# A change to a kernel

A Trainium2 kernel in Tile for eight cores. Each change is traced through the code before it is run; then its result is given, and at the end why.

## The inputs

From the reference program:

~~~python
kernel_name = 'mk_cond_seq_d1_seqx_r4_0dc797'
~~~

The reference program's inputs, by name, type and shape, before any split over the cores:

~~~text
x: bfloat16 [32, 64, 288]
cond_1152: bfloat16 [32, 288]
L0_cond_w_adaln: bfloat16 [288, 1728]
L0_cond_b_adaln: bfloat16 [1728]
L0_cond_w_qkv: bfloat16 [288, 864]
L0_cond_b_qkv: bfloat16 [864]
L0_cond_w_proj: bfloat16 [288, 288]
L0_cond_b_proj: bfloat16 [288]
L0_cond_w_gate: bfloat16 [288, 4]
L0_cond_w1: bfloat16 [4, 288, 1152]
L0_cond_b1: bfloat16 [4, 1152]
L0_cond_w2: bfloat16 [4, 1152, 288]
L0_cond_b2: bfloat16 [4, 288]
~~~

## The kernel

This version passes the check below. Lines that stand in the diff are not repeated here, as marked.

~~~python
import concourse.bass as bass
import concourse.tile as tile
from concourse import mybir
from concourse.kernels.custom_comms.operand import get_peer_info
from concourse.libnrt import ArmIdentity
from concourse.masks import make_identity
F32 = mybir.dt.float32
BF16 = mybir.dt.bfloat16
ALU = mybir.AluOpType
ACTF = mybir.ActivationFunctionType
AX = mybir.AxisListType
ENG = mybir.EngineType
C = 288
KC = 96
NH = 16
HD = 18
NE = 4
H = 1152
NCH = H // 128
EPS = 1e-6
def input_shard_spec():
    return {
        "x": (("core_a", "core_b", "hbm"), None, None),
        "cond_1152": (("core_a", "core_b", "hbm"), None),
    }
def free_ap(ap, dims):
    return bass.AP(ap.tensor, ap.offset, [list(ap.ap[0])] + [list(d) for d in dims])
def rows(k):
    return KC + 1 if k == 2 else KC
def kernel(tc: tile.TileContext, ins: dict, outs: list) -> None:
    nc = tc.nc
    x_d, cond_d = ins["x"], ins["cond_1152"]
    wa_d, ba_d = ins["L0_cond_w_adaln"], ins["L0_cond_b_adaln"]
    wq_d, bq_d = ins["L0_cond_w_qkv"], ins["L0_cond_b_qkv"]
    wp_d, bp_d = ins["L0_cond_w_proj"], ins["L0_cond_b_proj"]
    wg_d = ins["L0_cond_w_gate"]
    w1_d, b1_d = ins["L0_cond_w1"], ins["L0_cond_b1"]
    w2_d, b2_d = ins["L0_cond_w2"], ins["L0_cond_b2"]
    out = outs[0]
    groups = [list(range(8))]
    TT = range(2)
    def split(ap):
        return ap.rearrange("(k p) n -> p k n", p=KC)
    with (
# ... lines 45 to 52 stand in the diff
        x_sb = cp.tile([128, 2, C], BF16, name="x_sb")
        nc.sync.dma_start(
            out=x_sb[:],
            in_=x_d.rearrange("b n c -> (b n) c").rearrange("(t p) c -> p t c", p=128),
        )
        wa = cp.tile([KC + 1, 3, 6 * C], BF16, name="wa")
        wq = cp.tile([KC + 1, 3, 3 * C], BF16, name="wq")
        wp = cp.tile([KC + 1, 3, C], BF16, name="wp")
        wg = cp.tile([128, 3, NE], BF16, name="wg")
        b2 = cp.tile([128, C], BF16, name="b2")
        b1r = cp.tile([NE * NCH, 128], BF16, name="b1r")
        w1 = [cp.tile([128, 2, H], BF16, name=f"w1_{e}") for e in range(NE)]
        w1r = cp.tile([128, NE, 2, 128], BF16, name="w1r")
        w1s = cp.tile([128, 128], BF16, name="w1s")
        w2 = [cp.tile([128, NCH, C], BF16, name=f"w2_{e}") for e in range(NE)]
        nc.sync.dma_start(out=wa[0:KC, :, 0 : 2 * C], in_=split(wa_d[:, 0 : 2 * C]))
        nc.scalar.dma_start(out=wq[0:KC], in_=split(wq_d[:, :]))
        nc.sync.dma_start(out=wa[KC : KC + 1, 2, :], in_=ba_d[:].unsqueeze(0))
        nc.sync.dma_start(out=wq[KC : KC + 1, 2, :], in_=bq_d[:].unsqueeze(0))
        nc.sync.dma_start(out=wa[0:KC, :, 2 * C : 6 * C], in_=split(wa_d[:, 2 * C : 6 * C]))
        nc.sync.dma_start(out=wp[0:KC], in_=split(wp_d[:, :]))
        nc.sync.dma_start(out=wp[KC : KC + 1, 2, :], in_=bp_d[:].unsqueeze(0))
        warm = cp.tile([128, 128], BF16, name="warm")
        nc.vector.memset(warm[:], 0.0)
        ident = cp.tile([128, 128], BF16, name="ident")
        make_identity(nc, ident[:])
        nhalf = cp.tile([128, 1], F32, name="nhalf")
        nc.gpsimd.memset(nhalf[:], -0.5)
        hT = cp.tile([KC + 1, 3, 256], BF16, name="hT")
        oT = cp.tile([KC + 1, 3, 256], BF16, name="oT")
        nT = cp.tile([128, 3, 256], BF16, name="nT")
        sT = cp.tile([KC + 1, 3, 4], BF16, name="sT")
        for z in (sT, hT, oT):
            nc.vector.memset(z[KC : KC + 1, 2, :], 1.0)
        vaug = cp.tile([128, 4, NH, HD + 1], BF16, name="vaug")
        nc.gpsimd.memset(vaug[:, :, :, HD : HD + 1], 1.0)
        nc.vector.memset(wg[:], 0.0)
        nc.vector.memset(b2[:], 0.0)
        cwp = [cp.tile([128, 128], BF16, name=f"cwp{t}") for t in TT]
        l8 = [cp.tile([128, 8], F32, name=f"l8_{t}") for t in TT]
        for t in TT:
            nc.vector.memset(cwp[t][:], 0.0)
            nc.vector.memset(l8[t][:], -3e38)
        for e in range(NE):
            nc.sync.dma_start(out=w1[e][:], in_=w1_d[e, 0:256, :].rearrange("(k p) n -> p k n", p=128))
            if e == 0:
                for i in range(4):
                    for jj in range(2):
                        c0 = jj * 512 + i * 128
                        nc.sync.dma_start(
                            out=w1r[32 * i : 32 * i + 32, :, jj, :],
                            in_=w1_d[:, 256:288, c0 : c0 + 128].rearrange("e r c -> r e c"),
                        )
                for f in range(NE):
                    nc.sync.dma_start(out=w1s[32 * f : 32 * f + 32, :], in_=w1_d[f, 256:288, 1024:1152])
                nc.sync.dma_start(out=wg[:, 0:2, :], in_=wg_d[0:256, :].rearrange("(k p) n -> p k n", p=128))
                nc.sync.dma_start(out=wg[0:32, 2, :], in_=wg_d[256:288, :])
                nc.sync.dma_start(out=b1r[:], in_=b1_d.rearrange("e (j c) -> (e j) c", c=128))
                nc.sync.dma_start(out=b2[0:NE, :], in_=b2_d[:, :])
# ... lines 112 to 128 stand in the diff
                for cc in range(3):
                    for k in range(3):
                        nc.tensor.matmul(
                            ps[:, q, cc, :],
                            lhsT=wcol(q, cc, k),
                            rhs=sT[0 : rows(k), k, :],
                            start=(k == 0),
                            stop=(k == 2),
                        )
            sh = cp.tile([P, 3, 4], F32, name=name + "_sh")
            sc = cp.tile([P, 3, 4], F32, name=name + "_sc")
# ... lines 140 to 176 stand in the diff
                m[:],
                ps[:].rearrange("p k (b n) -> p k b n", b=2),
                sc[:, :, sl_].unsqueeze(3).broadcast_to([kc, 3, 2, 64]),
                op=ALU.mult,
            )
            nc.vector.tensor_tensor(
                dst[0:kc, :, t * 128 : (t + 1) * 128].rearrange("p k (b n) -> p k b n", b=2),
                m[:],
                sh[:, :, sl_].unsqueeze(3).broadcast_to([kc, 3, 2, 64]),
                op=ALU.add,
            )
        x1 = [cp.tile([128, C], F32, name=f"x1_{t}") for t in TT]
# ... lines 189 to 407 stand in the diff
                (octet(0), 0, 128),
                (octet(0), 128, 256),
                (octet(1), 0, 256),
                (octet(2), 0, 256),
                (octet(3), 0, 256),
                ([(e, 8, e, 0) for e in range(NE)], 0, 256),
            ]
            def hidden(group):
                units, c0, c1 = group
                n = c1 - c0
                slots = max(u[3] for u in units) + 1
                banks = [psS.tile([128, slots, n], F32, name=f"hps{i}", tag=f"s{i}") for i in range(4)]
                for e, j, i, s_ in units:
                    lhsT = w1s[32 * i : 32 * i + 32, :] if j == 8 else w1r[32 * i : 32 * i + 32, e, s_, :]
                    nc.tensor.matmul(
                        banks[i][:, s_, :], lhsT=lhsT, rhs=nT[32 * i : 32 * i + 32, 2, c0:c1],
# ... lines 424 to 431 stand in the diff
                            banks[i][:, s_, :], lhsT=w1[e][:, k, j * 128 : (j + 1) * 128], rhs=nT[:, k, c0:c1],
                            start=False, stop=(k == 1), skip_group_check=True,
                        )
                    g = e * NCH + j
# ... lines 436 to 447 stand in the diff
                units, c0, c1 = group
                if not (c0 <= 128 * t < c1):
                    return
                o0 = 128 * t - c0
                for e, j, i, s_ in sorted(units, key=lambda u: (u[2], u[3])):
                    left[t] -= 1
                    nc.tensor.matmul(
                        acc[t][:], lhsT=got[e, j][:, o0 : o0 + 128], rhs=w2[e][:, j, :],
                        start=False, stop=(left[t] == 0),
                    )
            def finish(t):
                tmp = wk.tile([128, C], F32, name="tmp", tag="tmp")
                nc.vector.tensor_tensor(tmp[:], acc[t][:], gm[t][:, 1], op=ALU.mult)
                nc.vector.tensor_tensor(res[t][:], tmp[:], x1[t][:], op=ALU.add)
            arms = {int(a.logical): a for a in (ArmIdentity(k, n=128) for k in range(128))}
            out_v = out.rearrange("b n c -> (b n) c").rearrange("(r t p) c -> p r t c", r=8, t=2)
            def send(t):
                for arm in tc.SwitchCoreId([ENG.Pool], n=128):
                    rank = arm.logical % 8
                    root = arms[arm.logical - rank]
                    if rank != 0:
                        peer = get_peer_info(arm.pa, root.pa)
                        cc.remote_dma(
                            every[t][:, rank, :],
                            res[t][:],
                            remote_sem=cc.sems[t],
                            pid=peer.peer_pid,
                            routing_id=peer.peer_routing_id,
                            dma_engine_mask=peer.peer_dma_mask,
                        )
                    else:
                        total = 0
                        for r in range(1, 8):
                            src = arms[arm.logical + r]
                            total += bin(get_peer_info(src.pa, arm.pa).peer_dma_mask).count("1")
                        if t == 0:
                            cc.wait_entry_barrier(synchronizes=[every[0][:], every[1][:]])
                        cc.wait_inc(cc.sems[t], total, acquire=[every[t][:]])
                nc.sync.dma_start(out=out_v[:, 1:8, t, :], in_=every[t][:, 1:8, :])
                nc.scalar.dma_start(out=out_v[:, 0, t, :], in_=res[t][:])
            def open_acc(t):
# ... lines 489 to 504 stand in the diff
                    expert_out(t, plan[n], got[n])
                finish(t)
                send(t)
~~~

## The check

Each version is built for the chip and then run in the instruction-level simulator with its race detector on. The run must end, and the outputs must be finite and agree with the reference within bounds. A version can fail by a data race, a semaphore race, a deadlock, NaN or inf, wrong values, a read of memory that it has not written, or a refusal by the build. The simulator fills memory that was never written with NaN and refuses most reads of bytes that still belong to an earlier tile. Tile gives a tile its slot at its first write; tiles of one tag take their slots in the order in which the code first writes them, while other ready work may be reordered; a deadlock over slots is found when the kernel is built. The race detector takes semaphore waits and drains, with what follows from them, as order. Queue order serves between TensorE's matmuls and transposes, except in the row-tile case below; on another engine it does not order a compute instruction's write after an earlier compute instruction's read, whatever the distance. It also counts as data races, when nothing orders them, two engines on one PSUM bank and 32-partition quadrant, reads included; two matmuls from different row tiles of one tiling mode into one bank and quadrant; and two Pool instructions in which different Q7 cores both read or both write the same 16 partitions, the cores being counted from each operand's start partition. A wait on an engine's compute instruction covers its earlier compute instructions. Most reads of SBUF or PSUM bytes last written under another tensor's name are refused, padding included.

## Change 1, to the kernel above

~~~diff
--- before.py
+++ after.py
@@ -45,8 +45,9 @@
         tc.sbuf_pool(name="const", bufs=1) as cp,
         tc.sbuf_pool(name="work", bufs=2) as wk,
         tc.sbuf_pool(name="hid", bufs=2) as hp,
-        tc.psum_pool(name="psA", bufs=4) as psA,
+        tc.psum_pool(name="psA", bufs=3) as psA,
         tc.psum_pool(name="psS", bufs=1) as psS,
+        tc.psum_pool(name="psW", bufs=1) as psW,
     ):
         cond = cp.tile([4, C], BF16, name="cond")
         nc.scalar.dma_start(out=cond[:], in_=cond_d[:, :])
@@ -112,17 +113,10 @@
             nc.sync.dma_start(out=w2[e][:], in_=w2_d[e].rearrange("(k p) n -> p k n", p=128))
         every = [cp.tile([128, 8, C], BF16, name=f"every{t}") for t in TT]
         res = [cp.tile([128, C], BF16, name=f"res{t}") for t in TT]
-        wps = psS.tile([128, 128], F32, name="wps", tag="s3")
-        for _ in range(90):
-            nc.tensor.matmul(wps[:], lhsT=warm[:], rhs=warm[:], start=True, stop=True)
-        th = wk.tile([4, C], F32, name="th")
-        nc.scalar.activation(th[:], cond[:], ACTF.Tanh, scale=0.5)
-        sl = wk.tile([4, C], BF16, name="sl")
-        nc.vector.scalar_tensor_tensor(sl[:], th[:], 1.0, cond[:], op0=ALU.add, op1=ALU.mult)
-        sps = psA.tile([KC, 3, 4], BF16, name="sps", tag="big")
-        for k in range(3):
-            nc.tensor.transpose(sps[:, k, :], sl[:, k * KC : (k + 1) * KC], ident[0:4, 0:4])
-        nc.vector.tensor_scalar(sT[0:KC], sps[:], 0.5, None, op0=ALU.mult)
+        wps = psW.tile([128, 128], F32, name="wps")
+        def keep_warm(n):
+            for _ in range(n):
+                nc.tensor.matmul(wps[:], lhsT=warm[:], rhs=warm[:], start=True, stop=True)
         def mod_cols(name, P, wcol):
             ps = psA.tile([P, 2, 3, 4], F32, name=name, tag="big")
             for q in range(2):
@@ -140,37 +134,33 @@
             nc.vector.tensor_scalar(sc[:], ps[:, 1], 1.0, None, op0=ALU.add)
             nc.vector.tensor_copy(sh[:], ps[:, 0])
             return sh, sc
-        def layernorm(src, tag, wide):
+        def layernorm_stats(src, tag):
             st = wk.tile([128, 6], F32, name="st_" + tag, tag="st_" + tag)
             nc.vector.bn_stats(st[:], src)
             mv = wk.tile([128, 2], F32, name="mv_" + tag, tag="mv_" + tag)
             nc.vector.bn_aggr(mv[:], st[:])
-            rs = wk.tile([128, 1], F32, name="rs_" + tag, tag="rs_" + tag)
             ve = wk.tile([128, 1], F32, name="ve_" + tag, tag="ve_" + tag)
             nc.vector.tensor_scalar(ve[:], mv[:, 1:2], EPS, None, op0=ALU.add)
+            rs = wk.tile([128, 1], F32, name="rs_" + tag, tag="rs_" + tag)
             nc.gpsimd.tensor_tensor(rs[:], ve[:], nhalf[:], op=ALU.pow)
-            n = 384 if wide else C
-            xh = wk.tile([128, n], BF16, name="xh_" + tag, tag="xh_" + tag)
+            return mv, rs
+        def layernorm_apply(src, stats, tag, wide):
+            mv, rs = stats
+            xh = wk.tile([128, 384 if wide else C], BF16, name="xh_" + tag, tag="xh_" + tag)
+            nc.vector.tensor_scalar(xh[:, 0:C], src, mv[:, 0:1], rs[:], op0=ALU.subtract, op1=ALU.mult)
             if wide:
-                nc.vector.tensor_scalar(
-                    xh[:, 0:256], src[:, 0:256], mv[:, 0:1], rs[:], op0=ALU.subtract, op1=ALU.mult
-                )
-                nc.gpsimd.tensor_scalar(
-                    xh[:, 256:384].rearrange("p (r c) -> p r c", r=4),
-                    src[:, 256:288].unsqueeze(1).broadcast_to([128, 4, 32]),
-                    mv[:, 0:1], rs[:], op0=ALU.subtract, op1=ALU.mult,
-                )
-            else:
-                nc.vector.tensor_scalar(xh[:], src, mv[:, 0:1], rs[:], op0=ALU.subtract, op1=ALU.mult)
+                nc.vector.tensor_copy(
+                    xh[:, C:384].rearrange("p (r c) -> p r c", r=3),
+                    xh[:, 256:C].unsqueeze(1).broadcast_to([128, 3, 32]),
+                )
             return xh
         def transposed(src, kc=KC):
             ps = psA.tile([kc, 3, 128], BF16, name="tp", tag="big")
             for k in range(3):
                 nc.tensor.transpose(ps[:, k, :], src[:, k * kc : (k + 1) * kc], ident[:])
             return ps
-        def modulate(xh, t, dst, sh, sc):
+        def modulate(ps, t, dst, sh, sc):
             kc = sh.shape[0]
-            ps = transposed(xh, kc)
             sl_ = slice(2 * t, 2 * t + 2)
             m = wk.tile([kc, 3, 2, 64], F32, name="m", tag="m")
             nc.vector.tensor_tensor(
@@ -189,219 +179,275 @@
         gm = [cp.tile([128, 2, C], F32, name=f"gm{t}") for t in TT]
         cols = [slice(t * 128, (t + 1) * 128) for t in TT]
         wqp = cp.tile([KC + 1, 3, 2 * NH * 32], BF16, name="wqp")
-        for k in range(3):
-            src = free_ap(wq[0 : rows(k), k, 0:1], [[HD, 2 * NH], [1, 32]])
-            dst = wqp[0 : rows(k), k].rearrange("p (h d) -> p h d", d=32)
-            if k == 0:
-                nc.scalar.copy(dst, src)
+        def repack(k, copy):
+            copy(
+                wqp[0 : rows(k), k].rearrange("p (h d) -> p h d", d=32),
+                free_ap(wq[0 : rows(k), k, 0:1], [[HD, 2 * NH], [1, 32]]),
+            )
+        srep = cp.tile([KC + 1, 3, 4, 64], BF16, name="srep")
+        wam = cp.tile([KC + 1, 3, 2, 4, 32], BF16, name="wam")
+        b1c = cp.tile([128, NE * NCH], F32, name="b1c")
+        qk = {}
+        vps, sps_, P, negm, pps, PT, ops_, oS, n2 = {}, {}, {}, {}, {}, {}, {}, {}, {}
+        def project_qk(t, part):
+            ps = psA.tile([128, 4, 128], F32, name="qk", tag="big")
+            for g in range(4):
+                c0 = part * 512 + g * 128
+                for k in range(3):
+                    nc.tensor.matmul(
+                        ps[:, g, :],
+                        lhsT=wqp[0 : rows(k), k, c0 : c0 + 128],
+                        rhs=hT[0 : rows(k), k, cols[t]],
+                        start=(k == 0),
+                        stop=(k == 2),
+                    )
+            dst = wk.tile([128, 4, 128], BF16, name=f"qk{part}", tag=f"qk{part}")
+            if part == 0:
+                nc.scalar.copy(dst[:], ps[:])
             else:
-                (nc.gpsimd if k == 2 else nc.vector).tensor_copy(dst, src)
-        xhs = [layernorm(x_sb[:, t, :], f"a{t}", False) for t in TT]
-        srep = cp.tile([KC + 1, 3, 4, 64], BF16, name="srep")
-        nc.gpsimd.tensor_copy(srep[0:KC], sT[0:KC].unsqueeze(3).broadcast_to([KC, 3, 4, 64]))
-        nc.gpsimd.memset(srep[KC : KC + 1, 2], 1.0)
-        wam = cp.tile([KC + 1, 3, 2, 4, 32], BF16, name="wam")
-        for k in range(3):
-            nc.gpsimd.tensor_copy(
-                wam[0 : rows(k), k],
-                free_ap(wa[0 : rows(k), k, 3 * C + 256 : 3 * C + 257], [[C, 2], [0, 4], [1, 32]]),
+                nc.vector.tensor_copy(dst[:], ps[:])
+            qk[t, part] = dst
+        def scores(t):
+            if t == 0:
+                for i in range(4):
+                    sps_[i] = psS.tile([128, 2, 4, 64], F32, name=f"s{i}", tag=f"s{i}")
+                    P[i] = cp.tile([128, 2, 4, 64], BF16, name=f"P{i}")
+            negm[t] = wk.tile([128, 4, 4], BF16, name="negm", tag="negm")
+            for g in range(4):
+                for i in range(4):
+                    for bb in range(2):
+                        nc.tensor.matmul(
+                            sps_[i][64 * bb : 64 * bb + 64, t, g, :],
+                            lhsT=qk[t, 0][32 * i : 32 * i + HD, g, 64 * bb : 64 * bb + 64],
+                            rhs=qk[t, 1][32 * i : 32 * i + HD, g, 64 * bb : 64 * bb + 64],
+                            start=(t == 0 and g == 0),
+                            stop=False,
+                            skip_group_check=True,
+                            tile_position=(32 * i, 64 * bb),
+                        )
+        def row_max(t, i):
+            nc.vector.tensor_reduce(negm[t][:, i, :], sps_[i][:, t], axis=AX.X, op=ALU.max, negate=True)
+        def softmax(t, i):
+            nc.tensor.matmul(
+                sps_[i][:, t],
+                lhsT=ident[:],
+                rhs=negm[t][:, i, :].unsqueeze(2).broadcast_to([128, 4, 64]),
+                start=False,
+                stop=True,
+                skip_group_check=True,
             )
-        for t in TT:
-            nc.gpsimd.memset(every[t][:], 0.0)
-        with tc.collective(replica_groups=groups, shared_outs=[every[0][:], every[1][:]], sems=2) as cc:
+            nc.scalar.activation(P[i][:, t], sps_[i][:, t], ACTF.Exp, scale=float(HD) ** -0.5)
+        def values(b):
+            ps = psA.tile([128, NH, HD], F32, name="vps", tag="big")
+            for k in range(3):
+                for dup in range(2):
+                    nc.tensor.matmul(
+                        ps[64 * dup : 64 * dup + 64].rearrange("p h d -> p (h d)"),
+                        lhsT=hT[0 : rows(k), k, b * 64 : b * 64 + 64],
+                        rhs=wq[0 : rows(k), k, 2 * C : 3 * C],
+                        start=(k == 0),
+                        stop=(k == 2),
+                        tile_position=(0, 64 * dup),
+                    )
+            nc.scalar.copy(vaug[:, b, :, 0:HD], ps[:])
+        def wcol2(q, cc, k):
+            if cc < 2:
+                c0 = (3 + q) * C + cc * 128
+                return wa[0 : rows(k), k, c0 : c0 + 128]
+            return wam[0 : rows(k), k, q].rearrange("p r c -> p (r c)")
+        def gate_mod(t, q, copy):
+            j = (2, 5)[q]
+            ps = psA.tile([128, C], F32, name="gps", tag="big")
+            for k in range(3):
+                nc.tensor.matmul(
+                    ps[:],
+                    lhsT=srep[0 : rows(k), k, 2 * t : 2 * t + 2].rearrange("p b n -> p (b n)"),
+                    rhs=wa[0 : rows(k), k, j * C : (j + 1) * C],
+                    start=(k == 0),
+                    stop=(k == 2),
+                )
+            copy(gm[t][:, q], ps[:])
+        def flip(t, i):
+            if i == 0:
+                pps[t] = psA.tile([128, 8, 128], BF16, name="pps", tag="big")
+                PT[t] = wk.tile([128, 8, 128], BF16, name="PT", tag="PT")
+            for gp in range(2):
+                nc.tensor.transpose(
+                    pps[t][:, 2 * i + gp, :], P[i][:, t, 2 * gp : 2 * gp + 2, :].rearrange("p g k -> p (g k)"), ident[:]
+                )
+        def flip_copy(t, half, copy):
+            copy(PT[t][:, 4 * half : 4 * half + 4], pps[t][:, 4 * half : 4 * half + 4])
+        def mix(t):
+            ops = [psA.tile([128, 8, HD + 1], F32, name=f"ops{h2}", tag="big") for h2 in range(2)]
+            ops_[t] = ops
+            for j in range(8):
+                i, gp = j // 2, j % 2
+                for h2 in range(2):
+                    for bb in range(2):
+                        nc.tensor.matmul(
+                            ops[h2][64 * bb : 64 * bb + 64, j, :],
+                            lhsT=PT[t][64 * h2 : 64 * h2 + 64, j, 64 * bb : 64 * bb + 64],
+                            rhs=vaug[64 * h2 : 64 * h2 + 64, 2 * t + bb, 8 * gp + 4 * h2 + i, :],
+                            start=True,
+                            stop=True,
+                            skip_group_check=True,
+                            tile_position=(64 * h2, 64 * bb),
+                        )
+        def normalise(t):
+            o_sb = wk.tile([128, NH, HD], BF16, name="o_sb", tag="o_sb")
+            oS[t] = o_sb
+            o_v = o_sb[:].rearrange("p (gp h2 i) d -> p h2 i gp d", gp=2, h2=2, i=4)
+            ops = ops_[t]
+            for h2 in range(2):
+                r = wk.tile([128, 8, 1], F32, name="r", tag="r")
+                nc.vector.reciprocal(r[:], ops[h2][:, :, HD : HD + 1])
+                nc.vector.tensor_tensor(
+                    o_v[:, h2],
+                    ops[h2][:, :, 0:HD].rearrange("p (i gp) d -> p i gp d", gp=2),
+                    r[:].rearrange("p (i gp) d -> p i gp d", gp=2).broadcast_to([128, 4, 2, HD]),
+                    op=ALU.mult,
+                )
+        def turn(t):
+            ps = transposed(oS[t][:].rearrange("p h d -> p (h d)"))
+            nc.scalar.copy(oT[0:KC, :, cols[t]], ps[:])
+        def project(t):
+            pj = psA.tile([128, C], F32, name="pj", tag="big")
+            for k in range(3):
+                nc.tensor.matmul(
+                    pj[:],
+                    lhsT=oT[0 : rows(k), k, cols[t]],
+                    rhs=wp[0 : rows(k), k, :],
+                    start=(k == 0),
+                    stop=(k == 2),
+                )
+            t2 = wk.tile([128, C], F32, name="t2", tag="t1")
+            nc.vector.tensor_tensor(t2[:], pj[:], gm[t][:, 0], op=ALU.mult)
+            nc.vector.tensor_tensor(x1[t][:], t2[:], x_sb[:, t, :], op=ALU.add)
+        cwT = [wk.tile([128, 128], BF16, name=f"cwT{t}", tag=f"cwT{t}") for t in TT]
+        cwb = cp.tile([128, NE, 256], BF16, name="cwb")
+        def logits(t):
+            lg = psA.tile([128, NE], F32, name="lg", tag="big")
+            for k in range(3):
+                nc.tensor.matmul(lg[:], lhsT=nT[:, k, cols[t]], rhs=wg[:, k, :], start=(k == 0), stop=(k == 2))
+            nc.vector.tensor_copy(l8[t][:, 0:NE], lg[:])
+        def gates(t):
+            l = l8[t]
+            m8 = wk.tile([128, 8], F32, name="m8", tag="m8")
+            nc.vector.max(m8[:], l[:])
+            nm = wk.tile([128, 1], F32, name="nm", tag="nm")
+            nc.vector.tensor_scalar(nm[:], m8[:, 0:1], m8[:, 1:2], -0.5, op0=ALU.add, op1=ALU.mult)
+            tg = wk.tile([128, NE], F32, name="tg", tag="tg")
+            nc.scalar.activation(tg[:], l[:, 0:NE], ACTF.Tanh, bias=nm[:])
+            nc.vector.tensor_scalar(tg[:], tg[:], 0.5, 0.5, op0=ALU.mult, op1=ALU.add)
+            nc.vector.scalar_tensor_tensor(
+                cwp[t][:, 0:NE], l[:, 0:NE], m8[:, 1:2], tg[:], op0=ALU.is_ge, op1=ALU.mult
+            )
+        def gate_rows(t):
+            cps = psA.tile([128, 128], BF16, name="cps", tag="big")
+            nc.tensor.transpose(cps[:], cwp[t][:], ident[:])
+            nc.vector.tensor_copy(cwT[t][:], cps[:])
+            bps = psA.tile([128, NE, 128], F32, name="bps", tag="big")
+            for e in range(NE):
+                nc.tensor.matmul(
+                    bps[:, e, :], lhsT=ident[:, e : e + 1].broadcast_to([128, 128]), rhs=cwT[t][:],
+                    start=True, stop=True, skip_group_check=True,
+                )
+            nc.vector.tensor_copy(cwb[:, :, cols[t]], bps[:])
+        def bias_cols():
+            ps = psA.tile([128, NE * NCH], BF16, name="b1ps", tag="big")
+            nc.tensor.transpose(ps[:], b1r[:], ident[0 : NE * NCH, 0 : NE * NCH])
+            nc.vector.tensor_copy(b1c[:], ps[:])
+        with tc.manual_schedule(engines={ENG.PE, ENG.DVE, ENG.Activation}):
+            keep_warm(32)
+            th = wk.tile([4, C], F32, name="th")
+            nc.scalar.activation(th[:], cond[:], ACTF.Tanh, scale=0.5)
+            sl = wk.tile([4, C], BF16, name="sl")
+            st1 = [layernorm_stats(x_sb[:, 0, :], "a0")]
+            nc.vector.scalar_tensor_tensor(sl[:], th[:], 1.0, cond[:], op0=ALU.add, op1=ALU.mult)
+            slps = psA.tile([KC, 3, 4], BF16, name="slps", tag="big")
+            for k in range(3):
+                nc.tensor.transpose(slps[:, k, :], sl[:, k * KC : (k + 1) * KC], ident[0:4, 0:4])
+            st1.append(layernorm_stats(x_sb[:, 1, :], "a1"))
+            nc.vector.tensor_scalar(sT[0:KC], slps[:], 0.5, None, op0=ALU.mult)
+            keep_warm(8)
+            repack(0, nc.scalar.copy)
+            repack(2, nc.gpsimd.tensor_copy)
+            xh1 = [layernorm_apply(x_sb[:, t, :], st1[t], f"a{t}", False) for t in TT]
+            repack(1, nc.vector.tensor_copy)
+            nc.gpsimd.tensor_copy(srep[0:KC], sT[0:KC].unsqueeze(3).broadcast_to([KC, 3, 4, 64]))
+            nc.gpsimd.memset(srep[KC : KC + 1, 2], 1.0)
+            for k in range(3):
+                nc.gpsimd.tensor_copy(
+                    wam[0 : rows(k), k],
+                    free_ap(wa[0 : rows(k), k, 3 * C + 256 : 3 * C + 257], [[C, 2], [0, 4], [1, 32]]),
+                )
+            for t in TT:
+                nc.gpsimd.memset(every[t][:], 0.0)
             sh1, sc1 = mod_cols(
                 "m1", KC, lambda q, cc, k: wa[0 : rows(k), k, q * C + cc * KC : q * C + (cc + 1) * KC]
             )
+            tp = [transposed(xh1[t]) for t in TT]
             for t in TT:
-                modulate(xhs[t], t, hT, sh1, sc1)
-            qk = []
-            for t in TT:
-                pair = []
-                for part in range(2):
-                    ps = psA.tile([128, 4, 128], F32, name="qk", tag="big")
-                    for g in range(4):
-                        c0 = part * 512 + g * 128
-                        for k in range(3):
-                            nc.tensor.matmul(
-                                ps[:, g, :],
-                                lhsT=wqp[0 : rows(k), k, c0 : c0 + 128],
-                                rhs=hT[0 : rows(k), k, cols[t]],
-                                start=(k == 0),
-                                stop=(k == 2),
-                            )
-                    dst = wk.tile([128, 4, 128], BF16, name=f"qk{part}", tag=f"qk{part}")
-                    nc.scalar.copy(dst[:], ps[:])
-                    pair.append(dst)
-                qk.append(pair)
-            P, negm = [], []
-            def scores(t):
-                qT, kT = qk[t]
-                Pt = wk.tile([128, 4, 4, 64], BF16, name="P", tag="P")
-                nm = wk.tile([128, 4, 4], BF16, name="negm", tag="negm")
-                sps_ = []
-                for i in range(4):
-                    s_ps = psS.tile([128, 4, 64], F32, name=f"s{i}", tag=f"s{i}")
-                    sps_.append(s_ps)
-                for g in range(4):
-                    for i in range(4):
-                        for bb in range(2):
-                            nc.tensor.matmul(
-                                sps_[i][64 * bb : 64 * bb + 64, g, :],
-                                lhsT=qT[32 * i : 32 * i + HD, g, 64 * bb : 64 * bb + 64],
-                                rhs=kT[32 * i : 32 * i + HD, g, 64 * bb : 64 * bb + 64],
-                                start=(g == 0),
-                                stop=False,
-                                skip_group_check=True,
-                                tile_position=(32 * i, 64 * bb),
-                            )
-                for i in range(4):
-                    nc.vector.tensor_reduce(nm[:, i, :], sps_[i][:], axis=AX.X, op=ALU.max, negate=True)
-                    nc.tensor.matmul(
-                        sps_[i][:],
-                        lhsT=ident[:],
-                        rhs=nm[:, i, :].unsqueeze(2).broadcast_to([128, 4, 64]),
-                        start=False,
-                        stop=True,
-                        skip_group_check=True,
-                    )
-                    nc.scalar.activation(Pt[:, i], sps_[i][:], ACTF.Exp, scale=float(HD) ** -0.5)
-                P.append(Pt)
-            def values(t):
-                for bb in range(2):
-                    b = 2 * t + bb
-                    ps = psA.tile([128, NH, HD], F32, name="vps", tag="big")
-                    for k in range(3):
-                        for dup in range(2):
-                            nc.tensor.matmul(
-                                ps[64 * dup : 64 * dup + 64].rearrange("p h d -> p (h d)"),
-                                lhsT=hT[0 : rows(k), k, b * 64 : b * 64 + 64],
-                                rhs=wq[0 : rows(k), k, 2 * C : 3 * C],
-                                start=(k == 0),
-                                stop=(k == 2),
-                                tile_position=(0, 64 * dup),
-                            )
-                    nc.scalar.copy(vaug[:, b, :, 0:HD], ps[:])
-            for t in TT:
-                scores(t)
-                values(t)
-            def wcol2(q, cc, k):
-                if cc < 2:
-                    c0 = (3 + q) * C + cc * 128
-                    return wa[0 : rows(k), k, c0 : c0 + 128]
-                return wam[0 : rows(k), k, q].rearrange("p r c -> p (r c)")
+                modulate(tp[t], t, hT, sh1, sc1)
+            keep_warm(16)
+            project_qk(0, 0)
+            project_qk(0, 1)
+            project_qk(1, 0)
+            scores(0)
+            project_qk(1, 1)
+            for i in range(4):
+                row_max(0, i)
+            values(0)
+            softmax(0, 0)
+            values(1)
+            softmax(0, 1)
+            scores(1)
+            for i in range(2):
+                row_max(1, i)
+            flip(0, 0)
+            softmax(0, 2)
+            flip(0, 1)
+            flip_copy(0, 0, nc.vector.tensor_copy)
+            softmax(0, 3)
+            for i in range(2, 4):
+                row_max(1, i)
+            flip(0, 2)
+            gate_mod(0, 0, nc.scalar.copy)
+            softmax(1, 0)
+            flip(0, 3)
+            flip_copy(0, 1, nc.scalar.copy)
+            softmax(1, 1)
+            values(2)
+            values(3)
+            mix(0)
+            normalise(0)
+            softmax(1, 2)
+            softmax(1, 3)
+            for i in range(4):
+                flip(1, i)
+            flip_copy(1, 0, nc.vector.tensor_copy)
+            flip_copy(1, 1, nc.scalar.copy)
+            turn(0)
+            gate_mod(1, 0, nc.scalar.copy)
+            mix(1)
+            project(0)
+            normalise(1)
+            st2 = {0: layernorm_stats(x1[0][:], "b0")}
+            turn(1)
             sh2, sc2 = mod_cols("m2", 128, wcol2)
-            def gate_mods(t):
-                for q, j in enumerate((2, 5)):
-                    ps = psA.tile([128, C], F32, name="gps", tag="big")
-                    for k in range(3):
-                        nc.tensor.matmul(
-                            ps[:],
-                            lhsT=srep[0 : rows(k), k, 2 * t : 2 * t + 2].rearrange("p b n -> p (b n)"),
-                            rhs=wa[0 : rows(k), k, j * C : (j + 1) * C],
-                            start=(k == 0),
-                            stop=(k == 2),
-                        )
-                    nc.scalar.copy(gm[t][:, q], ps[:])
-            PT = []
-            def flip(t):
-                pps = psA.tile([128, 8, 128], BF16, name="pps", tag="big")
-                PTt = wk.tile([128, 8, 128], BF16, name="PT", tag="PT")
-                for j in range(8):
-                    i, gp = j // 2, j % 2
-                    nc.tensor.transpose(
-                        pps[:, j, :], P[t][:, i, 2 * gp : 2 * gp + 2, :].rearrange("p g k -> p (g k)"), ident[:]
-                    )
-                nc.vector.tensor_copy(PTt[:, 0:4], pps[:, 0:4])
-                nc.scalar.copy(PTt[:, 4:8], pps[:, 4:8])
-                PT.append(PTt)
-            def mix(t):
-                o_sb = wk.tile([128, NH, HD], BF16, name="o_sb", tag="o_sb")
-                o_v = o_sb[:].rearrange("p (gp h2 i) d -> p h2 i gp d", gp=2, h2=2, i=4)
-                ops = [psA.tile([128, 8, HD + 1], F32, name=f"ops{h2}", tag="big") for h2 in range(2)]
-                for j in range(8):
-                    i, gp = j // 2, j % 2
-                    for h2 in range(2):
-                        for bb in range(2):
-                            nc.tensor.matmul(
-                                ops[h2][64 * bb : 64 * bb + 64, j, :],
-                                lhsT=PT[t][64 * h2 : 64 * h2 + 64, j, 64 * bb : 64 * bb + 64],
-                                rhs=vaug[64 * h2 : 64 * h2 + 64, 2 * t + bb, 8 * gp + 4 * h2 + i, :],
-                                start=True,
-                                stop=True,
-                                skip_group_check=True,
-                                tile_position=(64 * h2, 64 * bb),
-                            )
-                for h2 in range(2):
-                    r = wk.tile([128, 8, 1], F32, name="r", tag="r")
-                    nc.vector.reciprocal(r[:], ops[h2][:, :, HD : HD + 1])
-                    nc.vector.tensor_tensor(
-                        o_v[:, h2],
-                        ops[h2][:, :, 0:HD].rearrange("p (i gp) d -> p i gp d", gp=2),
-                        r[:].rearrange("p (i gp) d -> p i gp d", gp=2).broadcast_to([128, 4, 2, HD]),
-                        op=ALU.mult,
-                    )
-                ps = transposed(o_sb[:].rearrange("p h d -> p (h d)"))
-                nc.scalar.copy(oT[0:KC, :, cols[t]], ps[:])
-            def project(t):
-                pj = psA.tile([128, C], F32, name="pj", tag="big")
-                for k in range(3):
-                    nc.tensor.matmul(
-                        pj[:],
-                        lhsT=oT[0 : rows(k), k, cols[t]],
-                        rhs=wp[0 : rows(k), k, :],
-                        start=(k == 0),
-                        stop=(k == 2),
-                    )
-                t2 = wk.tile([128, C], F32, name="t2", tag="t1")
-                nc.vector.tensor_tensor(t2[:], pj[:], gm[t][:, 0], op=ALU.mult)
-                nc.vector.tensor_tensor(x1[t][:], t2[:], x_sb[:, t, :], op=ALU.add)
-            cwT = [wk.tile([128, 128], BF16, name=f"cwT{t}", tag=f"cwT{t}") for t in TT]
-            cwb = cp.tile([128, NE, 256], BF16, name="cwb")
-            def gates(t):
-                lg = psA.tile([128, NE], F32, name="lg", tag="big")
-                for k in range(3):
-                    nc.tensor.matmul(
-                        lg[:], lhsT=nT[:, k, cols[t]], rhs=wg[:, k, :], start=(k == 0), stop=(k == 2)
-                    )
-                l = l8[t]
-                nc.vector.tensor_copy(l[:, 0:NE], lg[:])
-                m8 = wk.tile([128, 8], F32, name="m8", tag="m8")
-                nc.vector.max(m8[:], l[:])
-                nm = wk.tile([128, 1], F32, name="nm", tag="nm")
-                nc.vector.tensor_scalar(nm[:], m8[:, 0:1], m8[:, 1:2], -0.5, op0=ALU.add, op1=ALU.mult)
-                tg = wk.tile([128, NE], F32, name="tg", tag="tg")
-                nc.scalar.activation(tg[:], l[:, 0:NE], ACTF.Tanh, bias=nm[:])
-                nc.vector.tensor_scalar(tg[:], tg[:], 0.5, 0.5, op0=ALU.mult, op1=ALU.add)
-                nc.vector.scalar_tensor_tensor(
-                    cwp[t][:, 0:NE], l[:, 0:NE], m8[:, 1:2], tg[:], op0=ALU.is_ge, op1=ALU.mult
-                )
-                cps = psA.tile([128, 128], BF16, name="cps", tag="big")
-                nc.tensor.transpose(cps[:], cwp[t][:], ident[:])
-                nc.vector.tensor_copy(cwT[t][:], cps[:])
-                bps = psA.tile([128, NE, 128], F32, name="bps", tag="big")
-                for e in range(NE):
-                    nc.tensor.matmul(
-                        bps[:, e, :], lhsT=ident[:, e : e + 1].broadcast_to([128, 128]), rhs=cwT[t][:],
-                        start=True, stop=True, skip_group_check=True,
-                    )
-                nc.vector.tensor_copy(cwb[:, :, cols[t]], bps[:])
-            b1c = cp.tile([128, NE * NCH], F32, name="b1c")
-            def bias_cols():
-                ps = psA.tile([128, NE * NCH], BF16, name="b1ps", tag="big")
-                nc.tensor.transpose(ps[:], b1r[:], ident[0 : NE * NCH, 0 : NE * NCH])
-                nc.vector.tensor_copy(b1c[:], ps[:])
-            for t in TT:
-                flip(t)
-                gate_mods(t)
-                mix(t)
+            project(1)
+            n2[0] = layernorm_apply(x1[0][:], st2[0], "b0", True)
+            st2[1] = layernorm_stats(x1[1][:], "b1")
+            gate_mod(0, 1, nc.scalar.copy)
+            gate_mod(1, 1, nc.scalar.copy)
             bias_cols()
-            for t in TT:
-                project(t)
-            xh2 = [layernorm(x1[t][:], f"b{t}", True) for t in TT]
-            for t in TT:
-                modulate(xh2[t], t, nT, sh2, sc2)
-            for t in TT:
-                gates(t)
+            keep_warm(20)
+            tp2 = transposed(n2[0], 128)
+            modulate(tp2, 0, nT, sh2, sc2)
+            n2[1] = layernorm_apply(x1[1][:], st2[1], "b1", True)
+            tp2 = transposed(n2[1], 128)
+            keep_warm(16)
+        with tc.collective(replica_groups=groups, shared_outs=[every[0][:], every[1][:]], sems=2) as cc:
             def octet(e):
                 return [(e, j, j % 4, j // 4) for j in range(8)]
             plan = [
@@ -424,8 +470,6 @@
                         start=(s_ == 0), stop=False, skip_group_check=True, tile_position=(32 * i, 0),
                     )
                 hs = [hp.tile([128, slots, n], BF16, name=f"hs{i}", tag=f"hs{i}") for i in range(4)]
-                hw = [hp.tile([128, slots, n], BF16, name=f"hw{i}", tag=f"hw{i}") for i in range(4)]
-                got = {}
                 for e, j, i, s_ in sorted(units, key=lambda u: (u[2], u[3])):
                     for k in range(2):
                         nc.tensor.matmul(
@@ -436,12 +480,18 @@
                     nc.scalar.activation(
                         hs[i][:, s_, :], banks[i][:, s_, :], ACTF.Gelu_apprx_tanh, bias=b1c[:, g : g + 1]
                     )
+                return hs
+            def weigh(group, hs):
+                units, c0, c1 = group
+                n = c1 - c0
+                slots = max(u[3] for u in units) + 1
+                hw = [hp.tile([128, slots, n], BF16, name=f"hw{i}", tag=f"hw{i}") for i in range(4)]
+                for e, j, i, s_ in units:
                     if s_ == slots - 1:
                         nc.vector.tensor_tensor(
                             hw[i][:], hs[i][:], cwb[:, e : e + 1, c0:c1].broadcast_to([128, slots, n]), op=ALU.mult
                         )
-                    got[e, j] = hw[i][:, s_, :]
-                return got
+                return {(e, j): hw[i][:, s_, :] for e, j, i, s_ in units}
             acc = []
             left = [NE * NCH, NE * NCH]
             def expert_out(t, group, got):
@@ -489,16 +539,25 @@
                 a_ = psA.tile([128, C], F32, name=f"acc{t}", tag="big")
                 nc.tensor.matmul(a_[:], lhsT=cwT[t][:], rhs=b2[:], start=True, stop=False)
                 acc.append(a_)
-            got = [hidden(plan[0]), hidden(plan[1])]
-            for t in TT:
-                open_acc(t)
+            logits(0)
+            hs = [hidden(plan[0])]
+            modulate(tp2, 1, nT, sh2, sc2)
+            gates(0)
+            logits(1)
+            gate_rows(0)
+            hs.append(hidden(plan[1]))
+            got = [weigh(plan[0], hs[0])]
+            gates(1)
+            open_acc(0)
             expert_out(0, plan[0], got[0])
-            got.append(hidden(plan[2]))
-            expert_out(1, plan[1], got[1])
-            for n in range(3, 6):
-                got.append(hidden(plan[n]))
-                if n < 5:
-                    for t in TT:
+            gate_rows(1)
+            open_acc(1)
+            got.append(weigh(plan[1], hs[1]))
+            for n in range(2, 6):
+                h = hidden(plan[n])
+                got.append(weigh(plan[n], h))
+                for t in TT:
+                    if n < 5:
                         expert_out(t, plan[n - 1], got[n - 1])
             for t in TT:
                 for n in (4, 5):
~~~

### Trace

Step 1. Hunks in order.
- Pools: psA drops to three slots; psS keeps tags s0 to s3; psW adds one.
- wps moves to psW under `keep_warm(n)`; the cond transpose moves down.
- layernorm splits into stats and apply; the wide form fills its tail by a VectorE copy; modulate takes a PSUM tile.
- Attention becomes small functions; P becomes four const tiles; each score bank holds both t; a `manual_schedule` block fixes PE, DVE and Activation order.
- The collective opens after that block.
- hidden returns hs; `weigh` builds hw; the tail loop is reordered.

Step 2. Banks. The tags are big x3, s0 to s3 and wps: 3+4+1 = 8, and the Trainium skill's PSUM page gives 8 banks of 2 KiB. `sps_[i]` is [128, 2, 4, 64] F32, 512 values, exactly one bank. wps takes 512 bytes and is never read. It fits. In SBUF, four P tiles of 1 KiB replace two of 2 KiB, so nothing grows there.

Step 3. Do the written-bits survive two t in one bank? The start is `start=(t == 0 and g == 0)`. For bank i, t=0, g=0, bb=0 clears quadrants 0 and 1, and bb=1 clears 2 and 3. Later g of t=0 land on clear bits and overwrite. `softmax(0, i)` writes only `sps_[i][:, t]` with start=False, so bits of t=0 are set and -max is added. `scores(1)` never starts: its columns are disjoint, their bits are still clear, so it overwrites. `softmax(1, i)` then adds. No later start touches the bank before the exps. The PSUM page's first idiom is exactly this form.

Step 4. Row tiles and bank conflicts. Row tile 32*i writes only bank i, so two row tiles of the 32-row mode never meet. The ident matmul uses all 128 rows, which is another tiling mode, so `scores(1)` followed by `softmax(0, 2)` falls under PE queue order, on disjoint columns. In mix, h2 chooses both row tile and bank. Between engines: `scores(1)` writes bank 2 after `row_max(0, 2)` read it, and exp(0,2) on ACT and row_max(1,2) on DVE both read bank 2. All go through one tile, where Tile orders two engines on one bank.

Step 5. Does the fixed order deadlock on the big tag's three slots A, B, C? First trips: slps A, m1 B, tp0 C, tp1 A (freed by the sT write, earlier on DVE), qk00 B (after sh), qk01 C, qk10 A (after the modulates). project_qk(1,1) takes B, needing ACT's copy of qk00, which waits only for `repack(0, ...)` and its matmuls. values(0) takes C after DVE's copy of qk01; values(1) takes A after ACT's copy of qk10. ACT then has vaug0, exp00, vaug1, exp01, matching the PE order. row_max(0,*) stands on DVE behind the qk11 copy, whose matmuls PE issues before softmax(0,0). No cycle here.

Step 6. Middle trip. pps0 B, gps C, values(2) A, then values(3) and the two ops tiles. `flip_copy(0, 0, ...)` needs flip(0,1), which PE places after softmax(0,2); that matmul needs only negm[0], finished long before. row_max(1,2) sits after flip_copy on DVE and is needed first by softmax(1,2), later on PE. `flip_copy(0, 1, ...)` on ACT needs flip(0,3), which needs exp03, ahead of it on ACT. mix(0) finds pps0, gps and vps copied out. Every wait points backwards.

Step 7. Tightest place: `mix(1)`, `project(0)`, `normalise(1)`. ops0 and ops1 of t=1 hold two slots until normalise(1), which stands after project(0)'s DVE work. pj therefore needs the third slot. Its earlier owners, pps1, turn(0)'s tp and gps, are evacuated by flip_copy(1,0), flip_copy(1,1), the oT copy and the gate copy, all before pj in their queues. So pj obtains it, t2 reads pj, and normalise(1) proceeds. The rest up to tp2 holds at most two briefly.

Step 8. After the block: tp2 stays live, lg0 takes another slot, `modulate(tp2, 1, ...)` frees tp2, then lg1, cps0, bps0, acc0, cps1, bps1, acc1 follow. acc0 lives to the end, leaving two for cps1 and bps1, both copied by DVE before acc1. Three suffice.

Step 9. hp tags, two slots each. hs0 and hs1 are both live until weigh(plan[0]) and weigh(plan[1]), which come before hidden(plan[2]). hw: plan 2 reuses plan 0's slot after expert_out(0, plan[0]); plan 3 reuses plan 1's after n=2; plan 4 plan 2's after n=3; plan 5 plan 3's after n=4. Does hidden(plan[1]) wait on anything later? It needs nT of t=1 (modulate above it) and the gelus of group 0. None of these wait on weigh.

Step 10. Counting. t=0 receives plans 0, 2, 3, 4, 5: 8+8+8+8+4 = 36; t=1 takes plan 1 instead of 0, also 36. At n=2, t=0 with plan[1] returns because c0 is 128. stop thus falls on the last matmul. acc[0] exists before the first expert_out, and acc[1] before its use.

Step 11. Values and first writes. Wide xh: C:384 is 96 columns, three copies of 256:288, so 256:384 holds four replicas; source and destination are disjoint, and Tile orders the same-engine read. cwb columns 0:128 come from gate_rows(0) before weigh(plan[0]), and 128:256 from gate_rows(1) before weigh(plan[1]). b1c is filled in the block. `vps` is an unused dict. qk, negm, PT and o_sb have two slots for two t.

Step 12. Pool neighbours. repack(2), srep, its memset, wam and the memsets of every keep their relative order; the two pows of a0 and a1 now precede repack(2), all starting at partition 0. The removed Pool tensor_scalar had as reader only the transpose. The memset at partition 96 is written by the core counted from its own start, and srep's copy stops at 95, so within srep they do not meet. Entry of the collective still follows the memsets of every; the sends are unchanged.

Step 13. What remains open is how `manual_schedule` treats work tied to the unlisted Pool queue, and mod_cols' left-out lines. No fault was met. The riskiest new access is `scores(1)` into banks already started for t=0, closed by `start=(t == 0 and g == 0)` with disjoint columns; next is pj with two ops live, closed by the gate copy preceding it. A pass is expected.

Verdict before the run: it passes the check (chance of passing: 80 in 100).

### Result

The version passed the check.

## Why change 1 passed

A near version read memory that it had not written, or went out of bounds:

~~~text
concourse.bass_interp.WorkerFailure: Worker process crashed during simulation: 1 (exit code 1), 2 (exit code 1), 3 (exit code 1), 4 (exit code 1), 5 (exit code 1), 6 (exit code 1), 7 (exit code 1), 8 (exit code 1)
Worker 1 raised RuntimeError: Attempt to read data for sbuf tensor cwb_206 (id: 50) accessed memory that's uninitialized
(The other workers' errors are in this exception's `raised`, and on stderr.)
~~~

From that version to this one (the hunks that bear on the fault; one other is left out):

~~~diff
--- before.py
+++ after.py
@@ -483,10 +481,16 @@
                         hs[i][:, s_, :], banks[i][:, s_, :], ACTF.Gelu_apprx_tanh, bias=b1c[:, g : g + 1]
                     )
+                return hs
+            def weigh(group, hs):
+                units, c0, c1 = group
+                n = c1 - c0
+                slots = max(u[3] for u in units) + 1
+                hw = [hp.tile([128, slots, n], BF16, name=f"hw{i}", tag=f"hw{i}") for i in range(4)]
+                for e, j, i, s_ in units:
                     if s_ == slots - 1:
                         nc.vector.tensor_tensor(
                             hw[i][:], hs[i][:], cwb[:, e : e + 1, c0:c1].broadcast_to([128, slots, n]), op=ALU.mult
                         )
-                    got[e, j] = hw[i][:, s_, :]
-                return got
+                return {(e, j): hw[i][:, s_, :] for e, j, i, s_ in units}
             acc = []
             left = [NE * NCH, NE * NCH]
@@ -537,21 +541,22 @@
                 acc.append(a_)
             logits(0)
-            got = [hidden(plan[0])]
+            hs = [hidden(plan[0])]
             modulate(tp2, 1, nT, sh2, sc2)
             gates(0)
             logits(1)
             gate_rows(0)
-            got.append(hidden(plan[1]))
+            hs.append(hidden(plan[1]))
+            got = [weigh(plan[0], hs[0])]
             gates(1)
+            open_acc(0)
+            expert_out(0, plan[0], got[0])
             gate_rows(1)
-            for t in TT:
-                open_acc(t)
-            expert_out(0, plan[0], got[0])
-            got.append(hidden(plan[2]))
-            expert_out(1, plan[1], got[1])
-            for n in range(3, 6):
-                got.append(hidden(plan[n]))
-                if n < 5:
-                    for t in TT:
+            open_acc(1)
+            got.append(weigh(plan[1], hs[1]))
+            for n in range(2, 6):
+                h = hidden(plan[n])
+                got.append(weigh(plan[n], h))
+                for t in TT:
+                    if n < 5:
                         expert_out(t, plan[n - 1], got[n - 1])
             for t in TT:
~~~

The place that could most easily have broken is the first read of `cwb`. A gelu group can start before its gates exist, but the multiply by `cwb` cannot.

In the near version that multiply stood inside `hidden`. There `got = [hidden(plan[0])]` came right after `logits(0)`, ahead of `gates(0)` and `gate_rows(0)`, so the code read `cwb[:, e : e + 1, 0:128]` before anything had written it. `got.append(hidden(plan[1]))` likewise stood ahead of `gate_rows(1)`, the writer of columns 128:256. The message names `cwb_206` as uninitialized. It does not name the read; plan 0's is the likely one.

This version returns only `hs` from `hidden` and puts the multiply in `weigh`. `got = [weigh(plan[0], hs[0])]` follows `gate_rows(0)`, and `got.append(weigh(plan[1], hs[1]))` follows `gate_rows(1)`. Plans 2 to 5 read all 256 columns after both.

The deciding rule comes from the code and the message: of the writes to its tile, Tile keeps a read behind only those that the code has already issued, and a read placed ahead of its only writer finds bytes that its tile has not written. In the kernel before the change both `gates(t)` calls, which then wrote `cwb`, preceded every `hidden`.

The trace in hindsight. The forecast was right. Step 11 decided it: "cwb columns 0:128 come from gate_rows(0) before weigh(plan[0])", and the matching clause for 128:256. Both hold against the code.

No step on which the pass rests is false. Recounted: 8 banks, 36 expert matmuls per accumulator (after the one in `open_acc`), 96 replica columns and the two-slot reuse of `hw` all agree.

Step 13 ranked `scores(1)` as the riskiest access, whereas the near version failed at `cwb`. Step 7's "holds at most two briefly" is not a bound that the code gives: the `gps` tiles of `gate_mod(0, 1)` and `gate_mod(1, 1)` and the `b1ps` tile of `bias_cols` may fill all three slots at once. No deadlock follows, since Activation and DVE copy them out without waiting for a later tile. Step 13 is also wrong that lines of `mod_cols` are left out: the diff and the kernel together print all of it. It left `manual_schedule` with the Pool queue open; the pass settles that for the build and the simulator. Behaviour on a chip: not run.

To carry over. When a change starts a stage ahead of the routine that computes its weights, find each tile slice the stage reads and check that the writing call stands earlier in the code, column range by column range.
